# A change to a kernel

A Trainium2 kernel in raw Bass. Each change is traced through the code before it is run; then its result is given, and at the end why.

## The inputs

From the reference program:

~~~python
kernel_name = 'mk_flamingo_gated_d4_seqx_r8_309f21'
~~~

The reference program's inputs, by name, type and shape:

~~~text
x: float32 [2, 512, 128]
ctx_1024: float32 [2, 77, 128]
mask_Bx1xSxS2_if1: int32 [2, 1, 512, 77]
g_xattn: float32 [4]
g_ffn: float32 [4]
L0_xattn_w_sim: float32 [384]
L0_xattn_b_sim: float32 [1]
L0_xattn_W_qv: float32 [512, 128]
L0_xattn_b_qv: float32 [128]
L0_ffn_w1_shared: float32 [128, 512]
L0_ffn_w2_shared: float32 [512, 128]
L0_ffn_w1_routed: float32 [8, 128, 512]
L0_ffn_w2_routed: float32 [8, 512, 128]
L0_ffn_w_router: float32 [128, 8]
L1_xattn_Wq: float32 [128, 1024]
L1_xattn_Wk: float32 [128, 1024]
L1_xattn_Wv: float32 [128, 1024]
L1_xattn_Wo: float32 [1024, 128]
L1_ffn_w1: float32 [512, 128]
L1_ffn_b1: float32 [512]
L1_ffn_w2: float32 [128, 512]
L1_ffn_b2: float32 [128]
L2_xattn_Wq: float32 [128, 128]
L2_xattn_Wk: float32 [128, 128]
L2_xattn_Wv: float32 [128, 128]
L2_xattn_Wo: float32 [128, 128]
L2_xattn_bo: float32 [128]
L2_ffn_w_gate: float32 [512, 128]
L2_ffn_w_up: float32 [512, 128]
L2_ffn_w_down: float32 [128, 512]
L3_xattn_Wq: float32 [128, 128]
L3_xattn_bq: float32 [128]
L3_xattn_Wk: float32 [128, 128]
L3_xattn_bk: float32 [128]
L3_xattn_Wv: float32 [128, 128]
L3_xattn_bv: float32 [128]
L3_ffn_Wr: float32 [128, 8]
L3_ffn_br: float32 [8]
L3_ffn_W1: float32 [8, 128, 512]
L3_ffn_b1: float32 [8, 512]
L3_ffn_W2: float32 [8, 512, 128]
L3_ffn_b2: float32 [8, 128]
~~~

## The kernel

This version passes the check below. Parts that the changes do not touch are left out, as marked.

~~~python
from contextlib import ExitStack
import numpy as np
import concourse.bass as bass
from concourse import mybir
ALU = mybir.AluOpType
ACT = mybir.ActivationFunctionType
F32 = mybir.dt.float32
BF16 = mybir.dt.bfloat16
F32R = mybir.dt.float32r
I32 = mybir.dt.int32
U32 = mybir.dt.uint32
AX = mybir.AxisListType.X
RMAX = bass.bass_isa.ReduceOp.max
RADD = bass.bass_isa.ReduceOp.add
P = 128
B, SEQ, D = 2, 512, 128
TB = SEQ // P
T = B * TB
R = 77
E = 8
FF = 512
C = FF // P
H = 16
HR = H * R
CH = -(-HR // P)
HB = 512 // R
# ... lines 27 to 32 stand in the diff
MAGIC = 1.5 * 2.0 ** 23
# ... lines 34 to 37 left out
class Ring:
# ... lines 39 to 42 left out
    def bank(self, key):
        return self.banks[self.use[key][0]]
    def full(self, key):
        return self.full_sems[self.use[key][0]]
    def free(self, key):
        return self.free_sems[self.use[key][0]]
# ... lines 49 to 52 left out
    def filled(self, key):
        return self.full(key), self.use[key][1] + 1
    def freed(self, key):
        return self.free(key), self.use[key][1] + 1
def bank_keys():
    s = ["cb0"]
    o = []
# ... lines 60 to 81 stand in the diff
            if layer == "L2x" and n < B:
                s.append(("q2", n))
# ... lines 84 to 108 left out
def program(nc, a, out):
    ctx = ExitStack()
    with ctx:
        def sb(name, shape, dt=F32):
            return ctx.enter_context(nc.sbuf_tensor(name, shape, dt))
        def sem(name):
            return ctx.enter_context(nc.semaphore(name))
# ... lines 116 to 125 left out
        w_router = sb("w_router", [P, E])
        experts = sb("experts", [P, E + 1, 2, FF])
        wqT1 = sb("wqT1", [P, H * DH1 // P, D])
# ... lines 129 to 141 left out
        b1_3 = sb("b1_3", [P, E, C])
        ident = sb("ident", [P, P])
# ... lines 144 to 149 stand in the diff
        G = sb("G", [P, 8])
        m0 = sb("m0", [P, B, R])
        cb0 = sb("cb0_row", [1, B * R])
        m1 = sb("m1", [P, B, HR])
        n1 = sb("n1", [P, B, CH, D])
        kv2T = sb("kv2T", [P, 2, B * R])
        k2blk = sb("k2blk", [P, B, H, R])
        v2 = sb("v2", [P, B, CH, D])
# ... lines 158 to 173 left out
        ln = sb("ln", [P, T, D])
        lnT = sb("lnT", [P, T, P])
        lnTf = lnT[:, :, :].rearrange("p t n -> p (t n)")
        att_all = sb("att_all", [P, B * TB * (R + P)])
        att = att_all[:, 0:B * TB * R].rearrange("p (b t r) -> p b t r", b=B, t=TB)
        attT = att_all[0:R, B * TB * R:].rearrange("r (b n) -> r b n", b=B)
        amax = sb("amax", [P, B, TB])
        asum = sb("asum", [P, B, TB])
        hq_prod = sb("hq_prod", [P, 2, B, TB * P])
# ... lines 183 to 195 stand in the diff
        psums = sb("psums", [P, 4, 2, H])
# ... lines 197 to 203 left out
        sc3 = sb("sc3", [1, B, 8])
# ... lines 205 to 213 stand in the diff
            "p (w c r) -> p w c r", w=2, c=NK1)
        silu = pr[:, :, 0:FF]
# ... lines 216 to 224 left out
        w2s = acc[:, :, :, :].rearrange("p b t d -> p b (t d)")
# ... lines 226 to 231 stand in the diff
               hq_prod[:, :, :, :].rearrange("p w b n -> p (w b n)")[:, 0:HR]]
        b2_flat = m1[:, :, :].rearrange("p b n -> p (b n)")[0:1, 0:E * D]
# ... lines 234 to 239 left out
                        [sem(f"{name}{i}_free") for i in range(len(part))], keys)
# ... lines 241 to 248 stand in the diff
        const_ready = sem("const_ready")
        pool_step = sem("pool_step")
        dve_step = sem("dve_step")
# ... lines 252 to 260 stand in the diff
        wq_ready = sem("wq_ready")
# ... lines 262 to 271 left out
        gap_ready = sem("gap_ready")
        gap_exp = sem("gap_exp")
# ... lines 274 to 289 left out
        def ln_done(layer, b):
            return ln_ready, 2 * LAYERS.index(layer) + b + 1
        def lnT_done(layer, b):
            return TR.freed(("lnT", layer, b))
# ... lines 294 to 300 left out
        def _(sp):
            def ld(name, dst, src):
                sp.dma_start(dst, src).then_inc(ld_sem[name], 16)
# ... lines 304 to 318 left out
            ld("l2x", w2x[:, :, :], a["w2x"])
            ld("l2x", bo2[:, :], a["bo2"].partition_broadcast(P))
# ... lines 321 to 329 stand in the diff
            ld("l1f", b2_1[:, :], a["b2_1"].partition_broadcast(P))
            ld("l2f", fw_gu[:, :, :], a["fw_gu"])
            ld("l2f", fw_d[:, :, :], a["fw_d"])
# ... lines 333 to 339 stand in the diff
            ld("l3f", b2_flat, a["b2_3"])
            outr = out.rearrange("b (t p) d -> p (b t) d", p=P)
            for b in range(B):
                sp.wait_ge(x_final, b + 1)
                sp.dma_start(outr[:, b * TB:b * TB + TB, :], x[:, b * TB:b * TB + TB, :]).then_inc(stored, 16)
            sp.wait_ge(stored, 16 * B)
        @block.gpsimd
        def _(pool):
            pool.dma_start(gates[:, 0:4], a["g_xattn"].partition_broadcast(P)).then_inc(ld_sem["gates"], 16)
            pool.dma_start(gates[:, 4:8], a["g_ffn"].partition_broadcast(P)).then_inc(ld_sem["gates"], 16)
            pool.memset(ident[:, :], 0.0).then_inc(pool_step, 1)
            pool.memset(headmask[:, :], 1.0).then_inc(pool_step, 1)
            pool.memset(ones[:, :], 1.0)
            pool.memset(inv_seq[:, :], 1.0 / SEQ)
# ... lines 354 to 359 stand in the diff
            pool.affine_select(out=headmask[:, :], in_=headmask[:, :], compare_op=ALU.is_ge, fill=0.0,
                               base=0, pattern=[[-DH2, H]], channel_multiplier=1).then_inc(pool_step, 1)
            pool.wait_ge(pool_step, 3)
            pool.affine_select(out=headmask[:, :], in_=headmask[:, :], compare_op=ALU.is_ge, fill=0.0,
# ... lines 364 to 369 stand in the diff
            def add_bias(layer, bias, gate):
# ... lines 371 to 375 left out
                for b in range(B):
                    rows = x[:, b * TB:b * TB + TB, :]
# ... lines 378 to 380 left out
            def weight_totals():
                pool.wait_ge(wstat_ready, 1)
                pool.partition_all_reduce(wall[:, 0:2], wstat[:, 0:2], P, RMAX)
                pool.partition_all_reduce(wall[:, 2:5], wstat[:, 2:5], P, RADD).then_inc(wall_ready, 1)
            def normalise(layer):
                for n in range(T):
                    pool.wait_ge(p_recip, T * (layer == "L2x") + n + 1)
                    v = pr4[n % 4].rearrange("p (h r) -> p h r", h=H)
                    pool.tensor_tensor(v, v, psums[:, n % 4, 1, :].unsqueeze(2).to_broadcast([P, H, R]),
# ... lines 390 to 409 stand in the diff
                pool.partition_all_reduce(hall[:, i:i + 1], hmax[:, B * C + i:B * C + i + 1], P,
                                          RMAX).then_inc(amax_all, 1)
            pool.wait_ge(*loaded("l2x"))
# ... lines 413 to 415 left out
        def _(act):
            def copy_out(ring_, key, dst, src):
                act.wait_ge(*ring_.filled(key))
                act.activation(dst, src, ACT.Copy).then_inc(ring_.free(key), 1)
            def copy_chunks(key, dst, c0, c1):
                bank = TR.bank(key)
                act.wait_ge(*TR.filled(key))
                full = min(c1, HR // P)
                ins = act.activation(dst[:, c0:full, :],
                                     bank[:, 0:(full - c0) * P].rearrange("p (c k) -> p c k", k=P), ACT.Copy)
                if full < c1:
                    ins = act.activation(dst[0:HR - full * P, full, :],
                                         bank[0:HR - full * P, (full - c0) * P:(full - c0 + 1) * P], ACT.Copy)
                ins.then_inc(TR.free(key), 1)
            def transposed(layer, b):
                copy_out(TR, ("lnT", layer, b), lnTf[:, b * SEQ:b * SEQ + SEQ], TR.bank(("lnT", layer, b))[:, :])
# ... lines 432 to 436 left out
            def keys_values_1(w):
                for i in range(3):
                    n = min(3, NK1 - 3 * i)
                    copy_out(S, ("kv1", w, i), kv1T[:, w, 3 * i:3 * i + n, :],
                             S.bank(("kv1", w, i))[:, 0:n * B * R].rearrange("p (c r) -> p c r", c=n))
# ... lines 442 to 444 left out
            for b in range(B):
                act.wait_ge(*S.freed(("sim", b)))
                act.activation(att[:, b, :, :], att[:, b, :, :], ACT.Exp).then_inc(att_exp, 1)
# ... lines 448 to 463 stand in the diff
            act.wait_ge(*S.filled("k3"))
            act.activation(k3T[:, :], S.bank("k3")[:, 0:B * R], ACT.Identity, bias=b3x[:, 1:2]).then_inc(S.free("k3"), 1)
            for b in range(B):
                for i, (c0, c1) in enumerate(TCH):
                    copy_chunks(("n1", b, i), n1[:, b, :, :], c0, c1)
                if b == 0:
                    act.wait_ge(*S.filled("m3"))
# ... lines 471 to 496 stand in the diff
                    act.wait_ge(*S.freed((layer, n, len(HEADS) - 1)))
                    act.activation(pr4[n % 4], pr4[n % 4], ACT.Exp, scale=scale).then_inc(p_exp, 1)
# ... lines 499 to 565 left out
        def _(pe):
            def acquire(ring_, key):
                if ring_.reused(key):
                    pe.wait_ge(*ring_.freed_before(key))
                return ring_.bank(key)
            def transpose_rows(layer, b):
                key = ("lnT", layer, b)
                bank = acquire(TR, key)
                pe.wait_ge(*ln_done(layer, b))
                for t in range(TB):
                    ins = pe.transpose(bank[:, t * P:t * P + P], ln[:, b * TB + t, :], ident[:, :])
                ins.then_inc(TR.full(key), 1)
# ... lines 578 to 584 left out
            def transpose_chunks(key, src, c0, c1, id_):
                bank = acquire(TR, key)
                for c in range(c0, c1):
                    n = min(P, HR - c * P)
                    ins = pe.transpose(bank[0:n, (c - c0) * P:(c - c0 + 1) * P], src[:, c * P:c * P + n], id_[:, :])
                ins.then_inc(TR.full(key), 1)
# ... lines 591 to 597 stand in the diff
                    for c in range(3 * i, min(3 * i + 3, NK1)):
                        ins = pe.matmul(bank[:, (c - 3 * i) * B * R:(c - 3 * i + 1) * B * R],
                                        wkv1[:, w, c * P:c * P + P], ctxTf, start=True, stop=True)
                    ins.then_inc(S.full(("kv1", w, i)), 1)
# ... lines 602 to 607 left out
            for b in range(B):
                bank = acquire(S, ("sim", b))
                pe.wait_ge(*lnT_done("L0x", b))
                for t in range(TB):
                    o = bank[:, t * R:t * R + R]
# ... lines 613 to 620 stand in the diff
                    bank = acquire(S, key)
                    pe.wait_ge(*S.freed(("kv1", w, 2)))
                    for h in range(h0, h1):
                        p0, c = DH1 * (h // NK1), h % NK1
# ... lines 625 to 631 stand in the diff
                pe.matmul(bank[:, 0:1], ones[:, :], bat[:, b, 2:3], start=True, stop=True)
# ... lines 633 to 658 left out
            def m3_and_v3():
                bank = acquire(S, "m3")
                pe.wait_ge(*S.freed("k3"))
                pe.matmul(bank[:, 0:B * R], w3x[:, 0, :], k3T[:, :], start=True, stop=True)
                pe.matmul(bank[0:1, B * R:2 * B * R], b3x[:, 0:1], k3T[:, :], start=True, stop=True).then_inc(S.full("m3"), 1)
                bank = acquire(S, "v3")
                for b in range(B):
# ... lines 666 to 671 stand in the diff
            pe.matmul(bank[:, 0:B * R], w2x[:, 1, :], ctxTf, start=True, stop=True)
            pe.matmul(bank[:, B * R:2 * B * R], w2x[:, 2, :], ctxTf, start=True, stop=True).then_inc(S.full("kv2"), 1)
            pe.wait_ge(*loaded("l3x"))
            bank = acquire(S, "k3")
            pe.matmul(bank[:, 0:B * R], w3x[:, 1, :], ctxTf, start=True, stop=True).then_inc(S.full("k3"), 1)
            pe.wait_ge(*S.freed(("n1T", len(HALVES) - 1)))
            for b in range(B):
                for i, (c0, c1) in enumerate(TCH):
# ... lines 680 to 726 stand in the diff
# ... lines 727 to 895 left out
        def _(dve):
            steps = [0]
            def step(ins):
                steps[0] += 1
                ins.then_inc(dve_step, 1)
                dve.wait_ge(dve_step, steps[0])
# ... lines 902 to 933 left out
            dve.tensor_scalar(cb0[:, :], S.bank("cb0")[0:1, 0:B * R], b_sim[:, 0:1], None, ALU.add).then_inc(S.free("cb0"), 1)
            dve.wait_ge(*S.freed("cb0"))
            dve.wait_ge(*loaded("x1"))
            normalise("L0x", 1)
            dve.wait_ge(*loaded("mask"))
# ... lines 939 to 945 stand in the diff
                        return kv2T[:, w, b * R:b * R + R].unsqueeze(1).to_broadcast([P, H, R])
                    dve.tensor_tensor(k2blk[:, b, :, :], blocks(0), m, ALU.mult)
                    dve.tensor_tensor(v2T[b].rearrange("p (h r) -> p h r", h=H), blocks(1), m,
                                      ALU.mult).then_inc(v2T_ready, 1)
# ... lines 950 to 981 left out
            for b in range(B):
# ... lines 983 to 1019 stand in the diff
                for i, (w, op) in enumerate(((fw1[:, :], ALU.max), (flat(fw2), ALU.max), (fw_gu[:, 0, :], ALU.add),
                                             (fw_gu[:, 1, :], ALU.add), (flat(fw_d), ALU.add))):
                    ins = dve.tensor_reduce(wstat[:, i:i + 1], w, AX, op, apply_absolute_value=True)
                ins.then_inc(wstat_ready, 1)
            def weight_quantise():
# ... lines 1025 to 1038 left out
                for w, q in ((fw1[:, :], fw1q[:, :]), (flat(fw2), flat(fw2q)), (fw_gu[:, 0, :], guq[:, 0, :]),
# ... lines 1040 to 1070 stand in the diff
                    if n >= 4:
                        dve.wait_ge(*TR.filled(("pT", layer, n - 4, len(TCH) - 1)))
                    for i, (h0, h1) in enumerate(HEADS):
                        key = (layer, n, i)
                        v = S.bank(key)[:, 0:(h1 - h0) * R].rearrange("p (h r) -> p h r", h=h1 - h0)
                        dve.wait_ge(*S.filled(key))
# ... lines 1077 to 1084 stand in the diff
                        less_max(n + 1)
                    dve.wait_ge(p_exp, base + n + 1)
# ... lines 1087 to 1209 left out
            for b in range(B):
                rows, key = x[:, b * TB:b * TB + TB, :], ("L3f", b)
                dve.wait_ge(*O.filled(key))
                dve.scalar_tensor_tensor(rows, O.bank(key)[:, :].rearrange("p (t d) -> p t d", t=TB), G[:, 7:8],
                                         rows, ALU.mult, ALU.add).then_inc(x_final, 1)
def layout(i):
    def rows(w, n):
# ... lines 1217 to 1232 stand in the diff
        "b2_1": f["L1_ffn_b2"],
# ... lines 1234 to 1255 left out
~~~

## The check

Each version is built for the chip and then run in the instruction-level simulator with its race detector on. The run must end, and the outputs must be finite and agree with the reference within bounds. A version can fail by a data race, a semaphore race, a deadlock, NaN or inf, wrong values, a read of memory that it has not written, or a refusal by the build. The simulator fills memory that was never written with NaN and refuses most reads of bytes that still belong to an earlier tile.

## Change 1, to the kernel above

~~~diff
--- before.py
+++ after.py
@@ -27,6 +27,10 @@
 HEADS = [(h, min(h + HB, H)) for h in range(0, H, HB)]
 DH1, DH2 = 64, D // H
 NK1 = H * DH1 // P
+K2 = 2
+NB = (SEQ * B * K2 + E * (P - 1)) // P
+NW = E
+GRP = [(g, min(g + 4, NB)) for g in range(0, NB, 4)]
 HALVES = [(h, min(h + 3, half + H // 2)) for half in (0, H // 2) for h in range(half, half + H // 2, 3)]
 TCH = [(c, min(c + 4, CH)) for c in range(0, CH, 4)]
 EPS = 1e-5
@@ -60,22 +64,28 @@
     t = [("lnT", "L0x", b) for b in range(B)]
     s += [("kv1", 0, i) for i in range(3)]
     s += [("sim", b) for b in range(B)]
-    s += [("kv1", 1, i) for i in range(3)]
-    s += [("m1", i) for i in range(len(HALVES))]
     s += [("hc", b) for b in range(B)]
     t += [("aT0", b) for b in range(B)]
     s += [("hq", b) for b in range(B)]
     o += [("L0x", b) for b in range(B)]
+    t += [("lnT", "L0f", b) for b in range(B)]
+    s += [("router", b) for b in range(B)]
+    s += [("kv1", 1, i) for i in range(3)]
+    s += ["rank"]
+    s += [("m1", i) for i in range(len(HALVES))]
     s += [("n1T", i) for i in range(len(HALVES))]
     s += ["kv2", "k3", "m3", "v3"]
     t += [("n1", b, i) for b in range(B) for i in range(len(TCH))]
-    t += [("lnT", "L0f", b) for b in range(B)]
-    s += [("router", b) for b in range(B)]
+    s += [("sh", 0, c) for c in range(C)]
     t += [("v2", b, i) for b in range(B) for i in range(len(TCH))]
-    for b in range(B):
-        for e in range(E + 1):
-            s += [("h0", b, e, c) for c in range(C)]
-            o.append(("y0", b, e))
+    o += [("shy", 0)]
+    for g, (j0, j1) in enumerate(GRP):
+        t.append(("xgT", g))
+    for j in range(NB):
+        s.append(("bu", j))
+        o.append(("dn", j))
+    s += [("sh", 1, c) for c in range(C)]
+    o += [("shy", 1)]
     for layer in ("L1x", "L2x"):
         t += [("lnT", layer, b) for b in range(B)]
         for n in range(T):
@@ -144,6 +154,9 @@
         identb = sb("identb", [P, P], BF16)
         ones = sb("ones", [P, P])
         iota8 = sb("iota8", [P, E])
+        iotaj = sb("iotaj", [P, NB])
+        before = sb("before", [P, P], BF16)
+        onesb = sb("onesb", [P, P], BF16)
         headmask = sb("headmask", [P, H])
         inv_seq = sb("inv_seq", [P, 1])
         magic = sb("magic", [P, 1])
@@ -183,13 +196,20 @@
         hqT, prodT = hq_prod[:, 0, :, :], hq_prod[:, 1, :, :]
         bat = sb("bat", [P, B, 12])
         wb0 = sb("wb0", [P, B, D])
-        logits = sb("logits", [P, B, TB, E])
-        top = sb("top", [P, B, TB, 8])
-        topi = sb("topi", [P, B, TB, 8], U32)
-        topf = sb("topf", [P, B, TB, 8])
-        tw = sb("tw", [P, B, 4, TB])
-        cw = sb("cw", [P, B, TB, E])
-        cw2 = sb("cw2", [P, B, TB, E])
+        logits = sb("logits", [P, T, E])
+        top = sb("top", [P, T, 8])
+        topi = sb("topi", [P, T, 8], U32)
+        topf = sb("topf", [P, T, 8])
+        tw = sb("tw", [P, 3, T])
+        pw = sb("pw", [P, K2, T])
+        oh = sb("oh", [P, K2, T, E])
+        taken = sb("taken", [P, T, E], BF16)
+        nblk = sb("nblk", [P, 4, E])
+        slot = sb("slot", [P, T, E])
+        slots = sb("slots", [P, K2, T, E])
+        pos = sb("pos", [P, K2, T], U32)
+        eidf = sb("eidf", [P, NB])
+        eid = sb("eid", [P, NB], U32)
         hT = sb("hT", [P, 2, C, TB * P])
         acc = sb("acc", [P, B, TB, D])
         pmax = sb("pmax", [P, 4, H])
@@ -205,9 +225,6 @@
         top3 = sb("top3", [1, B, 8])
         top3i = sb("top3i", [1, B, 8], U32)
         b1s = sb("b1s", [P, B, C])
-        with ExitStack() as split:
-            w1S = split.enter_context(nc.sbuf_tensor("w1S", [P, 2, 2, FF], F32R))
-            lnS = split.enter_context(nc.sbuf_tensor("lnS", [P, 2, T * P], F32R))
         pr = sb("pr", [P, 3, HR])
         prT = sb("prT", [P, 2, CH, P])
         kv1T = hT[:, :, :, :].rearrange("p n c k -> p (n c k)")[:, 0:2 * NK1 * B * R].rearrange(
@@ -226,6 +243,14 @@
         ctxTf = ctxT[:, :, :].rearrange("p b r -> p (b r)")
         ex_flat = experts[:, :, :, :].rearrange("p e w n -> p (e w n)")
         b1_flat = b1_3[:, :, :].rearrange("p e c -> p (e c)")
+        xs = pr[:, :, :].rearrange("p n c -> p (n c)")[:, 0:NB * D].rearrange("p (j d) -> p j d", j=NB)
+        prTf = prT[:, :, :, :].rearrange("p n c k -> p (n c k)")
+        xgT = prTf[:, 0:2 * 4 * P].rearrange("p (g n) -> p g n", g=2)
+        hb = prTf[:, 2 * 4 * P:2 * 4 * P + 3 * C * P].rearrange("p (n c k) -> p n c k", n=3, c=C)
+        gy = ex_flat[:, 0:K2 * T * D].rearrange("p (k t d) -> p k t d", k=K2, t=T)
+        ysb = acc[:, 0, :, :]
+        zero = acc[:, 1, 0, :]
+        past = acc[:, 1, 1:3, :].rearrange("p a d -> p (a d)")[:, 0:NB * E].rearrange("p (j e) -> p j e", j=NB)
         nT = pr[:, 1:1 + B, :]
         pr4 = [pr[:, 0, :], pr[:, 1, :], pr[:, 2, :], att_all[:, 0:HR]]
         v2T = [wkv1[:, :, :].rearrange("p w n -> p (w n)")[:, 0:HR],
@@ -241,8 +266,10 @@
         S = ring("S", banks[0:4], s_keys)
         TR = ring("T", banks[4:6], t_keys)
         O = ring("O", banks[6:8], o_keys)
+        xg = nc.dram_tensor("xg", (NB * P, D), F32, kind="Internal").ap()
+        yg = nc.dram_tensor("yg", (NB * P, D), F32, kind="Internal").ap()
         DMAS = {"x0": 1, "x1": 1, "ctx": 4, "gates": 2, "l0x": 3, "wk1": 1, "l1x": 3, "l2x": 2, "l3x": 3, "mask": 1,
-                "l1f": 4, "l2f": 2, "l3f": 6, **{f"expert{k}": 2 for k in range(E + 1)}}
+                "l1f": 4, "l2f": 2, "l3f": 6, "shared": 2}
         ld_sem = {n: sem("loaded_" + n) for n in DMAS}
         def loaded(name):
             return ld_sem[name], 16 * DMAS[name]
@@ -252,9 +279,18 @@
         gates_ready = sem("gates_ready")
         m0_ready = sem("m0_ready")
         v2T_ready = sem("v2T_ready")
-        lnS_ready = sem("lnS_ready")
-        w1S_ready = sem("w1S_ready")
-        w1S_high = sem("w1S_high")
+        zero_ready = sem("zero_ready")
+        xg_zero = sem("xg_zero")
+        taken_ready = sem("taken_ready")
+        pos_ready = sem("pos_ready")
+        eid_ready = sem("eid_ready")
+        scattered = sem("scattered")
+        xs_loaded = [sem(f"xs{g}_loaded") for g in range(len(GRP))]
+        w_loaded = [sem(f"w{i}_loaded") for i in range(NW)]
+        ysb_full = sem("ysb_full")
+        y_stored = [sem(f"y{i}_stored") for i in range(4)]
+        gathered = [sem(f"gathered{t}") for t in range(T)]
+        combined = sem("combined")
         pen_ready = sem("pen_ready")
         wstat_ready = sem("wstat_ready")
         wall_ready = sem("wall_ready")
@@ -321,9 +357,11 @@
             ld("l3x", w3x[:, :, :], a["w3x"])
             ld("l3x", b3x[:, :], a["b3x"])
             ld("l3x", row_bv3[:, :], a["bv3"])
-            for k in range(E + 1):
-                ld(f"expert{k}", experts[:, k, 0, :], a["w1_0"][:, k, :])
-                ld(f"expert{k}", experts[:, k, 1, :], a["w2_0"][:, k, :])
+            ld("shared", experts[:, E, 0, :], a["w1_s"])
+            ld("shared", experts[:, E, 1, :], a["w2_s"])
+            sp.wait_ge(zero_ready, 1)
+            sp.dma_start(xg.rearrange("(j p) d -> p j d", p=P),
+                         zero.unsqueeze(1).to_broadcast([P, NB, D])).then_inc(xg_zero, 16)
             ld("l1f", fw1[:, :], a["fw1"])
             ld("l1f", fw2[:, :, :], a["fw2"])
             ld("l1f", fb1[:, :], a["fb1"])
@@ -333,7 +371,26 @@
             ld("l3f", wr3[:, :], a["wr3"])
             ld("l3f", br3[:, :], a["br3"])
             ld("l3f", b1_3[:, :, :], a["b1_3"])
-            sp.wait_ge(*O.filled(("y0", B - 1, E)))
+            def weights(j):
+                if j >= NW:
+                    sp.wait_ge(*O.filled(("dn", j - NW)))
+                e = sp.value_load(eid[0:1, j:j + 1], min_val=0, max_val=E - 1)
+                sp.dma_start(experts[:, j % NW, :, :].rearrange("p w n -> p (w n)"),
+                             a["w12_0"][bass.ds(e * P, P), :]).then_inc(w_loaded[j % NW], 16)
+            sp.wait_ge(eid_ready, 1)
+            for j in range(NW):
+                weights(j)
+            sp.wait_ge(scattered, 16 * K2 * T)
+            sp.wait_ge(*TR.filled(("n1", B - 1, len(TCH) - 1)))
+            for g, (j0, j1) in enumerate(GRP):
+                sp.dma_start(xs[:, j0:j1, :],
+                             xg[j0 * P:j1 * P, :].rearrange("(j p) d -> p j d", p=P)).then_inc(xs_loaded[g], 16)
+            for j in range(NB):
+                if j + NW < NB:
+                    weights(j + NW)
+                sp.wait_ge(ysb_full, j + 1)
+                sp.dma_start(yg[j * P:j * P + P, :], ysb[:, j % 4, :]).then_inc(y_stored[j % 4], 16)
+            sp.wait_ge(combined, B)
             ld("l3f", experts[:, 0:E, 0, :], a["w1_3"])
             ld("l3f", experts[:, 0:E, 1, :], a["w2_3"])
             sp.wait_ge(*O.filled(("L1x", B - 1)))
@@ -354,6 +411,7 @@
             pool.memset(magic[:, :], MAGIC)
             pool.iota(iota8[:, :], pattern=[[1, E]], base=0, channel_multiplier=0,
                       allow_small_or_imprecise_dtypes=True).then_inc(const_ready, 1)
+            pool.memset(zero, 0.0).then_inc(zero_ready, 1)
             pool.wait_ge(pool_step, 2)
             pool.affine_select(out=ident[:, :], in_=ident[:, :], compare_op=ALU.not_equal, fill=1.0,
                                base=0, pattern=[[-1, P]], channel_multiplier=1).then_inc(const_ready, 1)
@@ -364,6 +422,12 @@
                                base=DH2 - 1, pattern=[[DH2, H]], channel_multiplier=-1).then_inc(const_ready, 1)
             pool.wait_ge(const_ready, 2)
             pool.tensor_copy(identb[:, :], ident[:, :]).then_inc(const_ready, 1)
+            pool.iota(iotaj[:, :], pattern=[[1, NB]], base=0, channel_multiplier=0,
+                      allow_small_or_imprecise_dtypes=True).then_inc(const_ready, 1)
+            pool.memset(onesb[:, :], 1.0).then_inc(pool_step, 1)
+            pool.wait_ge(pool_step, 4)
+            pool.affine_select(out=before[:, :], in_=onesb[:, :], compare_op=ALU.is_ge, fill=0.0,
+                               base=-1, pattern=[[1, P]], channel_multiplier=-1).then_inc(const_ready, 1)
             for b in range(B):
                 pool.wait_ge(bmax_ready, b + 1)
                 pool.partition_all_reduce(bat[:, b, 1:2], bat[:, b, 0:1], P, RMAX).then_inc(bmax_all, 1)
@@ -390,20 +454,20 @@
                                        ALU.mult).then_inc(p_ready, 1)
             pool.wait_ge(*loaded("l0x"))
             add_bias("L0x", bqv0, 0)
-            for b in range(B):
-                for k in range(E + 1):
-                    n = b * (E + 1) + k
-                    pool.wait_ge(*loaded(f"expert{k}"))
-                    if n == 1:
-                        pool.wait_ge(*TR.filled(("n1", B - 1, len(TCH) - 1)))
-                    if n >= 2:
-                        pool.wait_ge(*S.filled(("h0", (n - 2) // (E + 1), (n - 2) % (E + 1), C - 1)))
-                    pool.tensor_copy(w1S[:, n % 2, 0, :], experts[:, k, 0, :]).then_inc(w1S_high, 1)
-                    pool.wait_ge(w1S_high, n + 1)
-                    pool.tensor_tensor(w1S[:, n % 2, 1, :], experts[:, k, 0, :], w1S[:, n % 2, 0, :],
-                                       ALU.subtract).then_inc(w1S_ready, 1)
-                    if n == 6:
-                        weight_totals()
+            pool.wait_ge(xg_zero, 16)
+            pool.wait_ge(pos_ready, 1)
+            for t in range(T):
+                for k in range(K2):
+                    pool.indirect_dma_start(out=xg, out_offset=bass.IndirectOffsetOnAxis(ap=pos[:, k, t:t + 1], axis=0),
+                                            in_=ln[:, t, :], in_offset=None).then_inc(scattered, 16)
+            weight_totals()
+            for i in range(4):
+                pool.wait_ge(y_stored[i], 16 * len(range(i, NB, 4)))
+            for t in range(T):
+                for k in range(K2):
+                    pool.indirect_dma_start(out=gy[:, k, t, :], out_offset=None, in_=yg,
+                                            in_offset=bass.IndirectOffsetOnAxis(ap=pos[:, k, t:t + 1], axis=0)
+                                            ).then_inc(gathered[t], 16)
             normalise("L1x")
             for i in range(2):
                 pool.wait_ge(amax_ready, i + 1)
@@ -448,16 +512,20 @@
                 act.wait_ge(bat_sub, b + 1)
                 act.activation(bat[:, b, 8:12], bat[:, b, 8:12], ACT.Exp,
                                accum_out=bat[:, b, 2:3]).then_inc(bat_exp, 1)
-            keys_values_1(1)
             def copy_heads(name, dst):
                 for i, (h0, h1) in enumerate(HALVES):
                     copy_out(S, (name, i), dst[:, :, h0 * R:h1 * R].rearrange("p b (h r) -> p h b r", r=R),
                              S.bank((name, i))[:, 0:(h1 - h0) * B * R].rearrange("p (h b r) -> p h b r", b=B, r=R))
+            for b in range(B):
+                copy_out(TR, ("aT0", b), attT[:, b, :], TR.bank(("aT0", b))[0:R, :])
+            for b in range(B):
+                copy_out(S, ("hq", b), hqT[:, b, :], S.bank(("hq", b))[:, :])
+            for b in range(B):
+                transposed("L0f", b)
+            keys_values_1(1)
+            act.wait_ge(gap_ready, 1)
+            act.activation(tw[:, 1, :], tw[:, 0, :], ACT.Exp).then_inc(gap_exp, 1)
             copy_heads("m1", m1)
-            for b in range(B):
-                copy_out(TR, ("aT0", b), attT[:, b, :], TR.bank(("aT0", b))[0:R, :])
-            for b in range(B):
-                copy_out(S, ("hq", b), hqT[:, b, :], S.bank(("hq", b))[:, :])
             copy_heads("n1T", nT)
             copy_out(S, "kv2", kv2T[:, :, :], S.bank("kv2")[:, 0:2 * B * R].rearrange("p (w r) -> p w r", w=2))
             act.wait_ge(*loaded("l3x"))
@@ -471,26 +539,32 @@
                     act.activation(cb3[:, :], S.bank("m3")[0:1, B * R:2 * B * R], ACT.Copy)
                     act.activation(m3[:, :], S.bank("m3")[:, 0:B * R], ACT.Copy).then_inc(S.free("m3"), 1)
                     copy_out(S, "v3", v3[:, :, :], S.bank("v3")[0:R, 0:B * D].rearrange("r (b d) -> r b d", b=B))
-            for b in range(B):
-                transposed("L0f", b)
-            for b in range(B):
-                act.wait_ge(gap_ready, b + 1)
-                act.activation(tw[:, b, 1, :], tw[:, b, 0, :], ACT.Exp).then_inc(gap_exp, 1)
-            for b in range(B):
-                for k in range(E + 1):
-                    n = b * (E + 1) + k
-                    for c in range(C):
-                        key = ("h0", b, k, c)
-                        act.wait_ge(*S.filled(key))
-                        if n >= 2 and c == 0:
-                            act.wait_ge(*O.filled(("y0", (n - 2) // (E + 1), (n - 2) % (E + 1))))
-                        act.activation(hT[:, n % 2, c, :], S.bank(key)[:, :], ACT.Silu).then_inc(S.free(key), 1)
-                    if b == 0 and k == 7:
-                        for bb in range(B):
-                            for j, (c0, c1) in enumerate(TCH):
-                                copy_chunks(("v2", bb, j), v2[:, bb, :, :], c0, c1)
-                    if b == B - 1 and k == 4:
-                        transposed("L1x", 0)
+            def shared(b):
+                for c in range(C):
+                    key = ("sh", b, c)
+                    act.wait_ge(*S.filled(key))
+                    act.activation(hT[:, b, c, :], S.bank(key)[:, :], ACT.Silu).then_inc(S.free(key), 1)
+            shared(0)
+            for bb in range(B):
+                for j, (c0, c1) in enumerate(TCH):
+                    copy_chunks(("v2", bb, j), v2[:, bb, :, :], c0, c1)
+            def group(g):
+                n = (GRP[g][1] - GRP[g][0]) * P
+                if g >= 2:
+                    act.wait_ge(*S.filled(("bu", GRP[g - 2][1] - 1)))
+                copy_out(TR, ("xgT", g), xgT[:, g % 2, 0:n], TR.bank(("xgT", g))[:, 0:n])
+            group(0)
+            for j in range(NB):
+                if j % 4 == 1 and j // 4 + 1 < len(GRP):
+                    group(j // 4 + 1)
+                key = ("bu", j)
+                act.wait_ge(*S.filled(key))
+                if j >= 3:
+                    act.wait_ge(*O.filled(("dn", j - 3)))
+                act.activation(hb[:, j % 3, :, :], S.bank(key)[:, :].rearrange("p (c k) -> p c k", c=C),
+                               ACT.Silu).then_inc(S.free(key), 1)
+            shared(1)
+            transposed("L1x", 0)
             def attention(layer, scale):
                 base = T * (layer == "L2x")
                 def exps(n):
@@ -591,7 +665,7 @@
             pe.wait_ge(*loaded("ctx"))
             bank = acquire(S, "cb0")
             pe.matmul(bank[0:1, 0:B * R], simw[:, 1:2], ctxTf, start=True, stop=True).then_inc(S.full("cb0"), 1)
-            pe.wait_ge(const_ready, 4)
+            pe.wait_ge(const_ready, 6)
             def keys_values_1(w):
                 for i in range(3):
                     bank = acquire(S, ("kv1", w, i))
@@ -613,8 +687,6 @@
                     pe.matmul(o, lnT[:, b * TB + t, :], m0[:, b, :], start=True, stop=False)
                     ins = pe.matmul(o, ones[0:1, :], cb0[:, b * R:b * R + R], start=False, stop=True)
                 ins.then_inc(S.full(("sim", b)), 1)
-            pe.wait_ge(*loaded("l1x"))
-            keys_values_1(1)
             def per_head(name, w, weight):
                 for i, (h0, h1) in enumerate(HALVES):
                     key = (name, i)
@@ -625,7 +697,6 @@
                         ins = pe.matmul(bank[:, (h - h0) * B * R:(h - h0 + 1) * B * R], weight[p0:p0 + DH1, c, :],
                                         kv1T[p0:p0 + DH1, w, c, :], start=True, stop=True)
                     ins.then_inc(S.full(key), 1)
-            per_head("m1", 0, wqT1)
             for b in range(B):
                 bank = acquire(S, ("hc", b))
                 pe.wait_ge(bat_exp, b + 1)
@@ -666,6 +737,26 @@
                     pe.matmul(bank[0:R, b * D:b * D + D], ctxT[:, b, :], w3x[:, 2, :], start=True, stop=False)
                     ins = pe.matmul(bank[0:R, b * D:b * D + D], ones[0:1, 0:R], row_bv3[:, :], start=False, stop=True)
                 ins.then_inc(S.full("v3"), 1)
+            for b in range(B):
+                transpose_rows("L0f", b)
+            for b in range(B):
+                bank = acquire(S, ("router", b))
+                pe.wait_ge(*lnT_done("L0f", b))
+                for t in range(TB):
+                    ins = pe.matmul(bank[:, t * E:t * E + E], lnT[:, b * TB + t, :], w_router[:, :], start=True, stop=True)
+                ins.then_inc(S.full(("router", b)), 1)
+            pe.wait_ge(*loaded("l1x"))
+            keys_values_1(1)
+            bank = acquire(S, "rank")
+            takenf = taken[:, :, :].rearrange("p t e -> p (t e)")
+            pe.wait_ge(taken_ready, 1)
+            pe.matmul(bank[:, 0:T * E], before[:, :], takenf, start=True, stop=False)
+            for i in range(1, T):
+                pe.matmul(bank[:, i * E:T * E], onesb[:, :], takenf[:, 0:(T - i) * E], start=False, stop=i == T - 1)
+            for t in range(T):
+                ins = pe.matmul(bank[:, T * E:T * E + E], onesb[:, :], taken[:, t, :], start=(t == 0), stop=(t == T - 1))
+            ins.then_inc(S.full("rank"), 1)
+            per_head("m1", 0, wqT1)
             per_head("n1T", 1, wo1)
             pe.wait_ge(*loaded("l2x"))
             bank = acquire(S, "kv2")
@@ -680,47 +771,59 @@
                     transpose_chunks(("n1", b, i), nT[:, b, :], c0, c1, ident)
                 if b == 0:
                     m3_and_v3()
-            for b in range(B):
-                transpose_rows("L0f", b)
-            for b in range(B):
-                bank = acquire(S, ("router", b))
-                pe.wait_ge(*lnT_done("L0f", b))
-                for t in range(TB):
-                    ins = pe.matmul(bank[:, t * E:t * E + E], lnT[:, b * TB + t, :], w_router[:, :], start=True, stop=True)
-                ins.then_inc(S.full(("router", b)), 1)
-            def expert_up(b, k):
-                n = b * (E + 1) + k
-                pe.wait_ge(lnS_ready, b + 1)
-                pe.wait_ge(w1S_ready, n + 1)
+            def shared_up(b):
                 for c in range(C):
-                    bank = acquire(S, ("h0", b, k, c))
-                    for i, (w, r) in enumerate(((0, 0), (0, 1), (1, 0))):
-                        ins = pe.matmul(bank[:, :], w1S[:, n % 2, w, c * P:c * P + P], lnS[:, r, b * SEQ:b * SEQ + SEQ],
-                                        start=(i == 0), stop=(i == 2))
-                    ins.then_inc(S.full(("h0", b, k, c)), 1)
-            def expert_down(b, k):
-                bank = acquire(O, ("y0", b, k))
-                pe.wait_ge(*S.freed(("h0", b, k, C - 1)))
+                    bank = acquire(S, ("sh", b, c))
+                    pe.matmul(bank[:, :], experts[:, E, 0, c * P:c * P + P], lnTf[:, b * SEQ:b * SEQ + SEQ],
+                              start=True, stop=True).then_inc(S.full(("sh", b, c)), 1)
+            def shared_down(b):
+                bank = acquire(O, ("shy", b))
+                pe.wait_ge(*S.freed(("sh", b, C - 1)))
                 for t in range(TB):
                     for c in range(C):
-                        ins = pe.matmul(bank[:, t * D:t * D + D], hT[:, (b * (E + 1) + k) % 2, c, t * P:t * P + P],
-                                        experts[:, k, 1, c * P:c * P + P], start=(c == 0), stop=(c == C - 1))
-                ins.then_inc(O.full(("y0", b, k)), 1)
-            order = [(b, k) for b in range(B) for k in range(E + 1)]
-            for i, (b, k) in enumerate(order):
-                if b == 0:
-                    pe.wait_ge(*loaded(f"expert{k}"))
-                expert_up(b, k)
-                if i >= 1:
-                    expert_down(*order[i - 1])
-                if b == 0 and k == 7:
-                    for bb in range(B):
-                        pe.wait_ge(v2T_ready, bb + 1)
-                        for j, (c0, c1) in enumerate(TCH):
-                            transpose_chunks(("v2", bb, j), v2T[bb], c0, c1, ident)
-                if b == B - 1 and k == 4:
-                    transpose_rows("L1x", 0)
-            expert_down(*order[-1])
+                        ins = pe.matmul(bank[:, t * D:t * D + D], hT[:, b, c, t * P:t * P + P],
+                                        experts[:, E, 1, c * P:c * P + P], start=(c == 0), stop=(c == C - 1))
+                ins.then_inc(O.full(("shy", b)), 1)
+            def group(g):
+                bank = acquire(TR, ("xgT", g))
+                pe.wait_ge(xs_loaded[g], 16)
+                for j in range(*GRP[g]):
+                    ins = pe.transpose(bank[:, (j % 4) * P:(j % 4 + 1) * P], xs[:, j, :], ident[:, :])
+                ins.then_inc(TR.full(("xgT", g)), 1)
+            def block_up(j):
+                bank = acquire(S, ("bu", j))
+                pe.wait_ge(*TR.freed(("xgT", j // 4)))
+                pe.wait_ge(w_loaded[j % NW], 16 * (j // NW + 1))
+                for c in range(C):
+                    ins = pe.matmul(bank[:, c * P:c * P + P], experts[:, j % NW, 0, c * P:c * P + P],
+                                    xgT[:, j // 4 % 2, j % 4 * P:(j % 4 + 1) * P], start=True, stop=True)
+                ins.then_inc(S.full(("bu", j)), 1)
+            def block_down(j):
+                bank = acquire(O, ("dn", j))
+                pe.wait_ge(*S.freed(("bu", j)))
+                for c in range(C):
+                    ins = pe.matmul(bank[:, 0:D], hb[:, j % 3, c, :], experts[:, j % NW, 1, c * P:c * P + P],
+                                    start=(c == 0), stop=(c == C - 1))
+                ins.then_inc(O.full(("dn", j)), 1)
+            pe.wait_ge(*loaded("shared"))
+            shared_up(0)
+            for bb in range(B):
+                pe.wait_ge(v2T_ready, bb + 1)
+                for j, (c0, c1) in enumerate(TCH):
+                    transpose_chunks(("v2", bb, j), v2T[bb], c0, c1, ident)
+            shared_down(0)
+            group(0)
+            for j in range(NB):
+                block_up(j)
+                if j % 4 == 1 and j // 4 + 1 < len(GRP):
+                    group(j // 4 + 1)
+                if j >= 2:
+                    block_down(j - 2)
+            block_down(NB - 2)
+            block_down(NB - 1)
+            shared_up(1)
+            shared_down(1)
+            transpose_rows("L1x", 0)
             def attention(layer):
                 def scores(n):
                     for i, (h0, h1) in enumerate(HEADS):
@@ -939,7 +1042,7 @@
             dve.tensor_scalar(penalty[:, :, :], mask[:, :, :], 0.0, MASKED, ALU.is_equal, ALU.mult).then_inc(pen_ready, 1)
             def head_blocks():
                 dve.wait_ge(*S.freed("kv2"))
-                dve.wait_ge(const_ready, 4)
+                dve.wait_ge(const_ready, 6)
                 for b in range(B):
                     m = headmask[:, :].unsqueeze(2).to_broadcast([P, H, R])
                     def blocks(w):
@@ -983,37 +1086,48 @@
                 dve.wait_ge(biased, b + 2)
                 update(("L0x", b), b, 0)
                 normalise("L0f", b)
-            dve.wait_ge(*TR.filled(("n1", B - 1, len(TCH) - 1)))
-            for b in range(B):
-                rows = slice(b * SEQ, b * SEQ + SEQ)
-                dve.wait_ge(*lnT_done("L0f", b))
-                step(dve.tensor_copy(lnS[:, 0, rows], lnTf[:, rows]))
-                dve.tensor_tensor(lnS[:, 1, rows], lnTf[:, rows], lnS[:, 0, rows], ALU.subtract).then_inc(lnS_ready, 1)
-            dve.wait_ge(const_ready, 4)
+            dve.wait_ge(const_ready, 6)
             for b in range(B):
                 key = ("router", b)
                 dve.wait_ge(*S.filled(key))
-                dve.tensor_copy(logits[:, b, :, :], S.bank(key)[:, 0:TB * E].rearrange("p (t e) -> p t e", t=TB)).then_inc(S.free(key), 1)
+                dve.tensor_copy(logits[:, b * TB:b * TB + TB, :],
+                                S.bank(key)[:, 0:TB * E].rearrange("p (t e) -> p t e", t=TB)).then_inc(S.free(key), 1)
                 dve.wait_ge(*S.freed(key))
-                for t in range(TB):
-                    ins = dve.max(top[:, b, t, :], logits[:, b, t, :])
+                for t in range(b * TB, b * TB + TB):
+                    ins = dve.max(top[:, t, :], logits[:, t, :])
                 step(ins)
-                for t in range(TB):
-                    dve.max_index(topi[:, b, t, :], top[:, b, t, :], logits[:, b, t, :])
-                dve.tensor_tensor(tw[:, b, 0, :], top[:, b, :, 1], top[:, b, :, 0], ALU.subtract).then_inc(gap_ready, 1)
-            for b in range(B):
-                step(dve.tensor_copy(topf[:, b, :, :], topi[:, b, :, :]))
-                dve.wait_ge(gap_exp, b + 1)
-                step(dve.tensor_scalar(tw[:, b, 2, :], tw[:, b, 1, :], 1.0, None, ALU.add))
-                step(dve.reciprocal(tw[:, b, 2, :], tw[:, b, 2, :]))
-                step(dve.tensor_tensor(tw[:, b, 3, :], tw[:, b, 1, :], tw[:, b, 2, :], ALU.mult))
-                for t in range(TB):
-                    dve.tensor_scalar(cw[:, b, t, :], iota8[:, :], topf[:, b, t, 0:1], tw[:, b, 2, t:t + 1],
-                                      ALU.is_equal, ALU.mult)
-                    ins = dve.tensor_scalar(cw2[:, b, t, :], iota8[:, :], topf[:, b, t, 1:2], tw[:, b, 3, t:t + 1],
-                                            ALU.is_equal, ALU.mult)
-                step(ins)
-                step(dve.tensor_tensor(cw[:, b, :, :], cw[:, b, :, :], cw2[:, b, :, :], ALU.add))
+                for t in range(b * TB, b * TB + TB):
+                    ins = dve.max_index(topi[:, t, :], top[:, t, :], logits[:, t, :])
+            step(ins)
+            step(dve.tensor_copy(topf[:, :, :], topi[:, :, :]))
+            step(dve.tensor_tensor(oh[:, :, :, :], iota8[:, :].unsqueeze(1).unsqueeze(1).to_broadcast([P, K2, T, E]),
+                                   topf[:, :, 0:K2].rearrange("p t k -> p k t").unsqueeze(3).to_broadcast([P, K2, T, E]),
+                                   ALU.is_equal))
+            dve.tensor_tensor(taken[:, :, :], oh[:, 0, :, :], oh[:, 1, :, :], ALU.add).then_inc(taken_ready, 1)
+            dve.tensor_tensor(tw[:, 0, :], top[:, :, 1], top[:, :, 0], ALU.subtract).then_inc(gap_ready, 1)
+            dve.wait_ge(*S.filled("rank"))
+            bank = S.bank("rank")
+            step(dve.tensor_scalar(nblk[:, 0, :], bank[:, T * E:T * E + E], P / 2 - 0.5, 1.0 / P, ALU.add, ALU.mult))
+            step(dve.tensor_scalar(nblk[:, 1, :], nblk[:, 0, :], MAGIC, MAGIC, ALU.add, ALU.subtract))
+            step(dve.tensor_tensor_scan(nblk[:, 2, :], ones[:, 0:E], nblk[:, 1, :], 0.0, ALU.mult, ALU.add))
+            step(dve.tensor_tensor(nblk[:, 3, :], nblk[:, 2, :], nblk[:, 1, :], ALU.subtract))
+            ins = dve.scalar_tensor_tensor(slot[:, :, :], nblk[:, 3, :].unsqueeze(1).to_broadcast([P, T, E]), float(P),
+                                           bank[:, 0:T * E].rearrange("p (t e) -> p t e", t=T), ALU.mult, ALU.add)
+            ins.then_inc(S.free("rank"), 1)
+            dve.wait_ge(*S.freed("rank"))
+            step(dve.tensor_tensor(slots[:, :, :, :], oh[:, :, :, :],
+                                   slot[:, :, :].unsqueeze(1).to_broadcast([P, K2, T, E]), ALU.mult))
+            dve.tensor_reduce(pos[:, :, :], slots[:, :, :, :], AX, ALU.add).then_inc(pos_ready, 1)
+            step(dve.tensor_tensor(past[:, :, :], nblk[:, 2, :].unsqueeze(1).to_broadcast([P, NB, E]),
+                                   iotaj[:, :].unsqueeze(2).to_broadcast([P, NB, E]), ALU.is_le))
+            step(dve.tensor_reduce(eidf[:, :], past[:, :, :], AX, ALU.add))
+            dve.tensor_scalar(eid[:, :], eidf[:, :], float(E - 1), None, ALU.min).then_inc(eid_ready, 1)
+            dve.wait_ge(gap_exp, 1)
+            step(dve.tensor_scalar(tw[:, 2, :], tw[:, 1, :], 1.0, None, ALU.add))
+            step(dve.reciprocal(tw[:, 2, :], tw[:, 2, :]))
+            dve.tensor_scalar(pw[:, 0, :], tw[:, 2, :], G[:, 4:5], None, ALU.mult)
+            dve.scalar_tensor_tensor(pw[:, 1, :], tw[:, 1, :], G[:, 4:5], tw[:, 2, :], ALU.mult, ALU.mult)
+            head_blocks()
             def weight_stats():
                 dve.wait_ge(*loaded("l1f"))
                 dve.wait_ge(*loaded("l2f"))
@@ -1040,31 +1154,38 @@
                              (fw_gu[:, 1, :], guq[:, 1, :]), (flat(fw_d), flat(dq))):
                     ins = dve.tensor_scalar(q, w, MAGIC, None, ALU.subtract)
                 ins.then_inc(wq_ready, 1)
-            for b in range(B):
-                for k in range(E + 1):
-                    key = ("y0", b, k)
-                    dve.wait_ge(*O.filled(key))
-                    y = O.bank(key)[:, :].rearrange("p (t d) -> p t d", t=TB)
-                    if k == 0:
-                        dve.tensor_copy(acc[:, b, :, :], y).then_inc(O.free(key), 1)
-                    else:
-                        dve.wait_ge(*O.freed(("y0", b, k - 1)))
-                        for t in range(TB):
-                            ins = dve.scalar_tensor_tensor(acc[:, b, t, :], y[:, t, :], cw[:, b, t, k - 1:k],
-                                                           acc[:, b, t, :], ALU.mult, ALU.add)
-                        ins.then_inc(O.free(key), 1)
-                    if b == 0 and k == 2:
-                        head_blocks()
-                    if b == 0 and k == 3:
-                        weight_stats()
-                    if b == 0 and k == 6:
-                        weight_quantise()
-                    if b == 1 and k == 2:
-                        normalise("L1x", 0)
-                dve.wait_ge(*O.freed(("y0", b, E)))
+            def add_shared(b):
+                key = ("shy", b)
                 rows = x[:, b * TB:b * TB + TB, :]
-                step(dve.scalar_tensor_tensor(rows, acc[:, b, :, :], G[:, 4:5], rows, ALU.mult, ALU.add))
-            normalise("L1x", 1)
+                dve.wait_ge(*O.filled(key))
+                dve.scalar_tensor_tensor(rows, O.bank(key)[:, :].rearrange("p (t d) -> p t d", t=TB), G[:, 4:5], rows,
+                                         ALU.mult, ALU.add).then_inc(O.free(key), 1)
+                dve.wait_ge(*O.freed(key))
+            def combine(b):
+                for t in range(b * TB, b * TB + TB):
+                    dve.wait_ge(gathered[t], 16 * K2)
+                    step(dve.scalar_tensor_tensor(x[:, t, :], gy[:, 0, t, :], pw[:, 0, t:t + 1], x[:, t, :],
+                                                  ALU.mult, ALU.add))
+                    ins = dve.scalar_tensor_tensor(x[:, t, :], gy[:, 1, t, :], pw[:, 1, t:t + 1], x[:, t, :],
+                                                   ALU.mult, ALU.add)
+                step(ins)
+                dve.sem_inc(combined, 1)
+                normalise("L1x", b)
+            add_shared(0)
+            for j in range(NB):
+                key = ("dn", j)
+                if j >= 4:
+                    dve.wait_ge(y_stored[j % 4], 16 * (j // 4))
+                dve.wait_ge(*O.filled(key))
+                dve.tensor_copy(ysb[:, j % 4, :], O.bank(key)[:, 0:D]).then_inc(O.free(key), 1)
+                dve.sem_inc(ysb_full, 1)
+                if j == 2:
+                    weight_stats()
+                if j == 8:
+                    weight_quantise()
+            add_shared(1)
+            combine(0)
+            combine(1)
             def attention(layer, finish):
                 base = T * (layer == "L2x")
                 def less_max(n):
@@ -1077,8 +1198,6 @@
                         step(dve.tensor_reduce(pmax[:, n % 4, h0:h1], v, AX, ALU.max))
                         dve.tensor_tensor(pr4[n % 4][:, h0 * R:h1 * R].rearrange("p (h r) -> p h r", h=h1 - h0), v,
                                           bc(pmax[:, n % 4, h0:h1], R), ALU.subtract).then_inc(S.free(key), 1)
-                if layer == "L1x":
-                    dve.wait_ge(*S.filled(("h0", B - 1, E, C - 1)))
                 less_max(0)
                 for n in range(T):
                     if 1 <= n < T - 1:
@@ -1217,16 +1336,16 @@
         return w.reshape(n, 128, -1).transpose(1, 0, 2)
     f = {k: np.asarray(v) for k, v in i.items()}
     c = f["ctx_1024"]
-    w1 = np.concatenate([f["L0_ffn_w1_shared"][None], f["L0_ffn_w1_routed"]])
-    w2 = np.concatenate([f["L0_ffn_w2_shared"][None], f["L0_ffn_w2_routed"]])
+    w2 = f["L0_ffn_w2_routed"].reshape(8, 4, 128, 128).transpose(0, 2, 1, 3).reshape(8, 128, 512)
     return {
         "x": f["x"], "mask": f["mask_Bx1xSxS2_if1"][:, 0],
         "ctxT": c.transpose(2, 0, 1), "ctx_rows": c.transpose(1, 0, 2),
         "g_xattn": f["g_xattn"], "g_ffn": f["g_ffn"],
         "simw": f["L0_xattn_w_sim"].reshape(3, 128).T, "b_sim": f["L0_xattn_b_sim"].reshape(1, 1),
         "wqv0": rows(f["L0_xattn_W_qv"], 4), "bqv0": f["L0_xattn_b_qv"],
-        "w_router": f["L0_ffn_w_router"], "w1_0": w1.transpose(1, 0, 2),
-        "w2_0": w2.reshape(9, 4, 128, 128).transpose(2, 0, 1, 3).reshape(128, 9, 512),
+        "w_router": f["L0_ffn_w_router"], "w1_s": f["L0_ffn_w1_shared"],
+        "w2_s": f["L0_ffn_w2_shared"].reshape(4, 128, 128).transpose(1, 0, 2).reshape(128, 512),
+        "w12_0": np.concatenate([f["L0_ffn_w1_routed"], w2], axis=2).reshape(8 * 128, 1024),
         "wqT1": rows(f["L1_xattn_Wq"].T, 8), "wk1": f["L1_xattn_Wk"], "wv1": f["L1_xattn_Wv"],
         "wo1": rows(f["L1_xattn_Wo"], 8),
         "fw1": f["L1_ffn_w1"].T, "fb1": f["L1_ffn_b1"].reshape(4, 128).T, "fw2": rows(f["L1_ffn_w2"].T, 4),
~~~

### Trace

**1. The diff, hunk by hunk.**
- Constants: K2=2, NB=(2048+1016)//128=23, NW=8, GRP of six groups (0-4, 4-8, 8-12, 12-16, 16-20, 20-23).
- `bank_keys`: reordered S, TR and O keys; new `rank`, `sh`, `shy`, `xgT`, `bu`, `dn`.
- SBUF: `iotaj`, `before`, `onesb`, routing tiles; `w1S` and `lnS` removed. Views: `xs` over `pr`, `xgT` and `hb` over `prT`, `gy` over `experts`, `ysb`/`zero`/`past` over `acc`.
- DRAM: `xg` and `yg`. New semaphores.
- SP: shared load, zero fill of `xg`, indexed weight loads, `xs` loads, `yg` stores.
- Pool: new constants, scatter, gather.
- ACT, PE: reordered copies, router moved earlier, rank matmuls, block pipeline.
- DVE: routing arithmetic, shared add, block evacuation, combine.
- Host layout: `w1_s`, `w2_s`, `w12_0`.

**2. Are 23 blocks enough?** The worst split of 2048 rows over 8 experts needs at most floor(3064/128)=23 blocks. `(n + 63.5)/128` rounded by MAGIC gives 0 for n=0, 1 for n=1 (0.504), 1 for n=128 (1.496) and 2 for n=129. This is a ceiling, so the count holds.

**3. Is the rank right?** `before` keeps 1 where -1 - p + i >= 0, so partition p < column i. The first matmul counts earlier rows of the same tile. For i=1..7, columns i*8..64 receive totals of tiles 0..7-i, so tile t receives every earlier tile. The second group starts at column 64 with `start=True`; by the Trainium skill's PSUM page that clears bits in the bank but not data, and the first group has already finished. All 72 columns fit in one bank. `slot` adds 128 times the exclusive scan, and `oh` selects one expert per k. The values are exact fp32 integers before the U32 write.

**4. Constants.** `const_ready` is raised by iota8, ident, headmask, identb, iotaj and before: 6. The printed waits moved from 4 to 6. `pool_step` reaches 4 only after onesb's memset, and `before` waits for 4. Any use in the left-out lines cannot be judged.

**5. Do the views fit?** `xs` uses 23*128=2944 of `pr`'s 3696 elements. `xgT` takes 1024 and `hb` takes 1536; together that is 2560, exactly `prT`'s 2*10*128. `past` takes 184 of 256. `nT` lies inside `pr` and overlaps `xs`; SP waits for `TR.filled(("n1", B - 1, len(TCH) - 1))` before loading, so PE has read `nT`. `gy` takes elements 0..2047, which are expert slots 0 and 1. Their last users are blocks 16 and 17, and Pool's waits on all `y_stored` close this. `kv1T` lies in `hT`; `shared(0)` waits for `sh`, a PE product issued after the n1T reads, and matmuls complete in order. SBUF growth is small and the total cannot be formed.

**6. Ring order.** The S keys run cb0, kv1(0), sim, hc, hq, router, kv1(1), rank, m1, n1T, kv2, k3, m3, v3, sh0, bu0..22, sh1. PE acquires in that order. TR runs lnT L0x, aT0, lnT L0f, n1, v2, xgT0..5, lnT L1x. O runs L0x, shy0, dn0..22, shy1. All agree.

**7. Can it deadlock?** ACT's `gap_ready` wait needs only the router, and DVE gives `gap_ready` before waiting on `rank`. `head_blocks` needs kv2, copied by ACT later, and precedes the v2 transposes. In SP's loop, j=0 loads block 8 after `dn0`; PE issues `dn0` in iteration 2, before `block_up(8)`. At j=14 SP loads block 22 after `dn14`, and from j=15 there are no more loads. ACT writes `hb[j%3]` after `dn(j-3)`, issued by PE at iteration j-1. Group 2's copy at j=5 waits for `bu3`. No cycle appears.

**8. Scatter and gather.** `xg_zero` at 16 orders the zero fill before scattering. SP waits for `scattered` at 16*16=256 before the `xs` loads, the full count of sixteen DMAs. `gathered[t]` is waited at 32, both gathers in full. `y_stored` counts are 6, 6, 6 and 5 stores, matching `len(range(i, NB, 4))`.

**9. Is `ysb` complete when SP stores it?** DVE does:
`dve.tensor_copy(ysb[:, j % 4, :], O.bank(key)[:, 0:D]).then_inc(O.free(key), 1)`
`dve.sem_inc(ysb_full, 1)`
SP does `sp.wait_ge(ysb_full, j + 1)` and then sends `ysb[:, j % 4, :]` to `yg`. The copy's completion raises only `O.free(key)`; SP never waits on that for `dn`. The other increment is a separate instruction. The Trainium skill's PSUM page says that an increment carried by a sequencer instruction can fire once earlier engine instructions are dispatched, not complete.

For j=0, the copy is dispatched, `ysb_full` becomes 1 at once, and SP may read `ysb[:,0,:]` while DVE writes it. Nothing stands between the two DVE lines. For j=1 the next `dve.wait_ge(*O.filled(key))` follows the increment of j=0, so it cannot delay it. For j=4 the wait on `y_stored[0]` at 16 protects the write against the earlier read, but not the new read against the write. For j=22 (slot 2) the same gap remains, and no later event repairs the store.

**10. Contrast with the other sites.** In `combine`, `step(ins)` makes DVE wait for its own last instruction before `dve.sem_inc(combined, 1)`, so that separate increment is ordered. In `add_shared`, `dve.wait_ge(*O.freed(key))` follows the add. The block loop has neither a `step` nor a wait on `O.freed(key)`. The write/read pair of step 9 stays unordered.

**11. Remaining places.** `eid` is published by `then_inc(eid_ready, 1)` on its writer. `pos` is published on its reduce. `pw` is read only after many stepped DVE instructions. The expert layout matches: `w12_0` rows e*128..e*128+127 hold 512 elements of w1 and 512 of w2. `past` counts cumulative blocks <= j, clamped to 7, so surplus blocks load a legal expert.

**12. Weighing.** Routing, ring order, aliasing and waits for progress hold. The standing fault is the unordered DVE write of `ysb` against SP's DMA read, present in all 23 blocks. The race detector should report it before any wrong number is compared. Remaining doubt is whether the separate increment is treated as waiting for the copy. The forecast is a data race on `ysb`.

Verdict before the run: it fails with a data race (chance of passing: 14 in 100).

### Result

The version was refused by the build.

~~~text
ValueError: Not accumulating in float32! This might be a precision bug. Fix or silence `with nc.allow_low_precision(reason=...):`
  line 1372, in kernel: program(nc, args, out)
  line 998, in program: @block.vector
  line 1120, in _: dve.tensor_reduce(pos[:, :, :], slots[:, :, :, :], AX, ALU.add).then_inc(pos_ready, 1)
~~~

## Trying a fix

The build refuses the `dve.tensor_reduce` of line 1120 because its add does not accumulate in float32. Its output `pos` is declared `[P, K2, T], U32`, although `slots` is F32; change 1 added both lines. Step 3 judged the values exact but missed this rule on the reduce's output. The addresses stay U32 for the scatter and gather, so this repair supplies an F32 sum, waits for it, and converts it in a second instruction that raises `pos_ready`. The expert count already does this through `eidf` and `eid`, and no other printed reduce of the change adds into an integer tile. Separately, the refusal hides the race of step 9, which the same patch closes: `ysb_full` needs a wait on `O.freed(key)` before it, so that the copy into `ysb` has completed.

~~~diff
--- before.py
+++ after.py
@@ -208,4 +208,5 @@
         slot = sb("slot", [P, T, E])
         slots = sb("slots", [P, K2, T, E])
+        posf = sb("posf", [P, K2, T])
         pos = sb("pos", [P, K2, T], U32)
         eidf = sb("eidf", [P, NB])
@@ -1118,5 +1119,6 @@
             step(dve.tensor_tensor(slots[:, :, :, :], oh[:, :, :, :],
                                    slot[:, :, :].unsqueeze(1).to_broadcast([P, K2, T, E]), ALU.mult))
-            dve.tensor_reduce(pos[:, :, :], slots[:, :, :, :], AX, ALU.add).then_inc(pos_ready, 1)
+            step(dve.tensor_reduce(posf[:, :, :], slots[:, :, :, :], AX, ALU.add))
+            dve.tensor_copy(pos[:, :, :], posf[:, :, :]).then_inc(pos_ready, 1)
             step(dve.tensor_tensor(past[:, :, :], nblk[:, 2, :].unsqueeze(1).to_broadcast([P, NB, E]),
                                    iotaj[:, :].unsqueeze(2).to_broadcast([P, NB, E]), ALU.is_le))
@@ -1179,4 +1181,5 @@
                 dve.wait_ge(*O.filled(key))
                 dve.tensor_copy(ysb[:, j % 4, :], O.bank(key)[:, 0:D]).then_inc(O.free(key), 1)
+                dve.wait_ge(*O.freed(key))
                 dve.sem_inc(ysb_full, 1)
                 if j == 2:
~~~

The reduce now adds in F32, and `step` completes it before the copy makes the U32 addresses. `posf` takes 16 elements, 64 bytes, per partition, a small risk to a space total that cannot be formed from the printed lines. The wait on `O.freed(key)` needs only the copy in front of it, so it cannot block. Faults in the indirect DMAs, the register loads of `eid` or the rank group may still show, since the build stopped before the simulator ran. Chance of passing: 57 in 100.

The patched version passed the check.

The run confirms that the F32 sum and its conversion satisfy the build, and that the whole version passes; the patched version was not run on a chip. The patch cures the fault and gives up no part of the change. The tries call `ysb` a race that the refusal hides; no run tested the pair without the new wait on `O.freed(key)`, so that hunk rests on the reading of step 9 alone.

## Why change 1 failed

The rule is the builder's: an add `tensor_reduce` must write float32 unless low precision is allowed explicitly, and it judges the output's dtype, not the values. Before the change no printed line reduced into an integer tile: `topi` was only copied into the F32 `topf` and compared there, and no address was computed from it.

Each row of `slots` has eight entries, of which `oh` leaves at most one nonzero, so the sum is a whole number that float32 holds exactly. Reducing into `posf` meets the rule itself and keeps the same slot numbers.

On a chip. The build refuses this version, so no program exists and nothing reaches a chip.

The trace in hindsight. Step 3 went wrong. It said "The values are exact fp32 integers before the U32 write" and treated exact values as enough, though there is no separate write: the reduce itself outputs U32. Step 11 passed the line again with "`pos` is published on its reduce", checking only its semaphore. The F32 `eidf` with its U32 copy `eid`, declared beside `pos`, would have shown the difference. Step 12 then said that the routing holds and forecast a data race, but the build stopped on a routing line.

Step 9 is a sound reading: `ysb_full` rises through a separate `dve.sem_inc`, which by the rule quoted there does not signal the copy's completion. Whether the race detector would report it is not known, since the build stopped first and the patched version already has the wait. Step 10's reading of `combined` holds, and the counts in steps 2, 5 and 8 recount correctly.

To carry over. When a change adds an add `tensor_reduce`, read the declared dtype of its output tile: this builder refuses an output that is not float32, however exact the values, unless low precision is allowed explicitly.
